# A change to a kernel

A Trainium2 kernel in raw Bass. Each change is traced through the code before it is run; then its result is given, and at the end why.

## The inputs

The reference program's inputs, by name, type and shape:

~~~text
L0_attn_hidden_states: float32 [2, 1024, 256]
L0_attn_Wx: float32 [128, 256]
L0_attn_bx: float32 [128]
L0_attn_Wz: float32 [512, 256]
L0_attn_bz: float32 [512]
L0_attn_conv_w: float32 [512, 1, 4]
L0_attn_conv_b: float32 [512]
L0_attn_WB: float32 [128, 256]
L0_attn_WC: float32 [512, 256]
L0_attn_Wdt_down: float32 [128, 256]
L0_attn_Wdt: float32 [512, 128]
L0_attn_bdt: float32 [512]
L0_attn_A_log: float32 [512, 16]
L0_attn_D: float32 [512]
L0_attn_Wout: float32 [256, 512]
L0_attn_bout: float32 [256]
L0_ffn_gate_kernel: float32 [256, 8]
L0_ffn_w0_kernel: float32 [8, 256, 512]
L0_ffn_w1_kernel: float32 [8, 256, 512]
L0_ffn_wo_kernel: float32 [8, 512, 256]
L0_c: float32 [2, 256]
L0_wmod: float32 [256, 1536]
~~~

## The kernel

This version passes the check below. Parts that the changes do not touch are left out, as marked.

~~~python
from contextlib import ExitStack
import numpy as np
import concourse.bass as bass
from concourse import mybir
F32 = mybir.dt.float32
BF16 = mybir.dt.bfloat16
U32 = mybir.dt.uint32
I32 = mybir.dt.int32
ALU = mybir.AluOpType
ACT = mybir.ActivationFunctionType
AX = mybir.AxisListType
P = 128
NB = 2
L = 1024
DM = 256
DIN = 512
DXB = 128
DS = 16
DC = 4
NE = 8
MLP = 512
T = NB * L
NT = T // P
NTB = L // P
KD = DM // P
CH = DIN // P
HF = 512
BLK = P // DS
# ... lines 29 to 31 left out
HB = P // (DIN // DXB) // DS
# ... lines 33 to 36 left out
NS = (2 * T - NE) // P + NE
EPS = 1e-5
XW = DM + 5
BX, CB, BDT, DD, BZ, CW, AL = 0, CH, 2 * CH, 3 * CH, 4 * CH, 5 * CH, 5 * CH + CH * DC
NCOL = AL + DIN // BLK
CI8, CIS, CYW, CTRI = P, P + NE, P + NE + NS, P + NE + NS + 2 * P - BLK
SPAIRS = (NS - 3) // 2
ZS = 3
assert NS % 2 and NS % ZS == 0
def adaln_mamba_moe(nc, x, cols, rows, consts, sels, cT, wmod, wx, wz, wB, wC, wdd, wdt, wout, gate, w0, w1, wo, out):
    ctx = ExitStack()
    with ctx:
        def sb(name, shape, dt=F32):
            return ctx.enter_context(nc.sbuf_tensor(name, shape, dt))
        def sem(name):
            return ctx.enter_context(nc.semaphore(name))
        xs_dram = nc.dram_tensor("expert_in_scratch", (NS * P, XW), F32, kind="Internal").ap()
        B_dram = nc.dram_tensor("B_parts_scratch", (NB * DXB, PARTS, L), BF16, kind="Internal").ap()
        A_dram = nc.dram_tensor("A_scratch", (DIN, DS), F32, kind="Internal").ap()
        C_dram = nc.dram_tensor("C_scratch", (NB * DIN, L), F32, kind="Internal").ap()
        PS = ctx.enter_context(nc.psum_tensor("PS", [P, 8, HF], F32))
        x_tok = sb("x_tok", [P, NT, DM])
        hT = sb("hT", [P, KD, T])
        uT = sb("uT", [P, NB * CH, L])
        col = sb("col", [P, NCOL])
        bdt2 = sb("bdt2", [P, CH])
        bx_rows = sb("bx_rows", [P, 1])
        acol = sb("acol", [P, CH, DS])
        negA = sb("negA", [P, NB, CH * DS])
        state_rows = sb("state_rows", [P, HB * DS])
        ident = sb("ident", [P, P])
        iota8 = sb("iota8", [P, NE])
        iota_s = sb("iota_s", [P, NS])
        tri_f = sb("tri_f", [P, P])
# ... lines 71 to 77 stand in the diff
        wz_sb = sb("wz_sb", [P, KD, DIN])
        wout_sb = sb("wout_sb", [P, CH, DM])
        w12 = sb("w12", [P, 4, NT])
        posu = sb("posu", [P, 2, NT], U32)
        etab = sb("etab", [P, NS], I32)
        ef = sb("ef", [P, NS])
        wsel = sb("wsel", [P, NS])
        wtab = sb("wtab", [P, NS])
        btab = sb("btab", [P, NS])
        ptab = sb("ptab", [P, NS], U32)
        nhalf = sb("nhalf", [P, NT])
        stat = sb("stat", [P, NT, 6])
        mv = sb("mv", [P, NT, 2])
        rstd = sb("rstd", [P, NT])
        Y = sb("Y", [P, NB * CH * L])
        POOL = 20 * 1024
        pool = sb("pool", [P, POOL])
# ... lines 95 to 104 left out
        xn = take(2 * 4 * DM).rearrange("p (r t n) -> p r t n", r=2, t=4)
# ... lines 106 to 109 left out
        gate_tmp = taps.rearrange("p r (b n) -> p r b n", b=NB)
        aturn = take(BLK * DS)[0:DIN // BLK]
        heads = take(HB * DS).rearrange("p (h s) -> p h s", h=HB)
        conv_by = take(CH * P).rearrange("p (c m) -> p c m", c=CH)
        cT_sb = take(KD * NB).rearrange("p (k n) -> p k n", k=KD)
        sc = take(KD * NB).rearrange("p (k n) -> p k n", k=KD)
        sc_wide = take(KD * NB * P).rearrange("p (k b n) -> p k b n", k=KD, b=NB)
        take = carve(pool, POOL)
        delta = take(NG * L).rearrange("p (g n) -> p g n", g=NG)
        wx_sb = take(KD * DXB).rearrange("p (k n) -> p k n", k=KD)
        w_conv = take(CH * P).rearrange("p (c m) -> p c m", c=CH)
        wB_sb = take(KD * DXB).rearrange("p (k n) -> p k n", k=KD)
        wC_sb = take(KD * DIN).rearrange("p (k n) -> p k n", k=KD)
        wdd_sb = take(KD * DXB).rearrange("p (k n) -> p k n", k=KD)
        wdt_sb = take(DIN)
# ... lines 125 to 129 left out
        wmod_sb = pool[:, POOL - KD * 6 * DM:POOL].rearrange("p (k n) -> p k n", k=KD)
# ... lines 131 to 141 left out
        w0_sb = take(NE * KD * MLP).rearrange("p (e k n) -> p e k n", e=NE, k=KD)
        w1_sb = take(NE * KD * MLP).rearrange("p (e k n) -> p e k n", e=NE, k=KD)
        v_st = take(2 * DIN).rearrange("p (r k n) -> p r k n", r=2, k=CH)
        x2n = take(2 * DM).rearrange("p (r n) -> p r n", r=2)
        x2m = take(2 * DM).rearrange("p (r n) -> p r n", r=2)
# ... lines 147 to 150 left out
        lgt = take(NT * NE).rearrange("p (t n) -> p t n", t=NT)
        oh = take(2 * NT * NE).rearrange("p (r t n) -> p r t n", r=2, t=NT)
        take = carve(Y, NB * CH * L)
        ohs = take(NT * NE, BF16)
        tri = take(P, BF16)
        ones = take(P, BF16)
        tots = take(NT * NE).rearrange("p (t n) -> p t n", t=NT)
        pre = take((NT + 1) * NE).rearrange("p (t n) -> p t n", t=NT + 1)
        cnt = take(NE)
        cnti = take(NE, I32)
        off = take(NE + 1)
        offr = take(NE)
        place = take(NT * NE).rearrange("p (t n) -> p t n", t=NT)
        ohp = take(2 * NT * NE).rearrange("p (r t n) -> p r t n", r=2, t=NT)
        posf = take(2 * NT).rearrange("p (r t) -> p r t", r=2)
        h2row = uT[:, :, :].rearrange("p c n -> p (c n)")[:, 0:NT * XW].rearrange("p (t n) -> p t n", t=NT)
        wo_sb = Y[:, :].rearrange("p (e k n) -> p e k n", e=NE, k=KM)
        take = carve(uT[:, :, :].rearrange("p c n -> p (c n)"), NB * CH * L)
        xg = take(2 * XW).rearrange("p (r n) -> p r n", r=2)
        xgT = take(2 * KD * P).rearrange("p (r k n) -> p r k n", r=2, k=KD)
        sil = take(2 * MLP).rearrange("p (r n) -> p r n", r=2)
        inter = take(2 * MLP).rearrange("p (r n) -> p r n", r=2)
# ... lines 173 to 179 stand in the diff
        stat_done, aggr_done, rstd_done = sem("stat_done"), sem("aggr_done"), sem("rstd_done")
        xn_done, turned, h_done = sem("xn_done"), sem("turned"), sem("h_done")
        six_mm, six_copied, x_mm, dt_mm, C_mm, C_copied = (sem(n) for n in ("six_mm", "six_copied", "x_mm", "dt_mm", "C_mm", "C_copied"))
        bx_in, heads_done, conv_by_done, w_conv_mm, w_conv_done = (
            sem(n) for n in ("bx_in", "heads_done", "conv_by_done", "w_conv_mm", "w_conv_done"))
        xpad_done, u_done, conv_mm, taps_in = sem("xpad_done"), sem("u_done"), sem("conv_mm"), [sem("taps_in0"), sem("taps_in1")]
        sp_abs, sp_exp, sp_w, sp_ln, sp_k, sp_sub, sp_min = (
            sem(n) for n in ("sp_abs", "sp_exp", "sp_w", "sp_ln", "sp_k", "sp_sub", "sp_min"))
        dt_free, delta_done, du_done = sem("dt_free"), sem("delta_done"), sem("du_done")
        B_hi, B_rest, B_mid, B_lo = (sem(n) for n in ("B_hi", "B_rest", "B_mid", "B_lo"))
        B_out, C_out = sem("B_out"), [sem("C_out0"), sem("C_out1")]
        a_over, b_over, c_over, passed = sem("a_over"), sem("b_over"), sem("c_over"), sem("passed")
        sel_done, stk_free = sem("sel_done"), sem("stk_free")
        stk_in, crep_in = [sem("stk_in0"), sem("stk_in1")], [sem(f"crep_in{h}") for h in range(RC)]
        brep_mm, exp_done, dbu_done, ud_done = sem("brep_mm"), sem("exp_done"), sem("dbu_done"), sem("ud_done")
        scan_done, prod_done, ysum_done, yev_done = sem("scan_done"), sem("prod_done"), sem("ysum_done"), sem("yev_done")
        d_done, zero_rows, xs_zeroed, z_mm, sz_done = (sem(n) for n in ("d_done", "zero_rows", "xs_zeroed", "z_mm", "sz_done"))
        v_done, o_mm, x2_step, aggr2_done, rstd2_done = (
            sem(n) for n in ("v_done", "o_mm", "x2_step", "aggr2_done", "rstd2_done"))
        m_step, kept, h2_mm, h2_done, g_mm = (sem(n) for n in ("m_step", "kept", "h2_mm", "h2_done", "g_mm"))
        route_step, count_mm, ex_done, max_done, index_done = (
            sem(n) for n in ("route_step", "count_mm", "ex_done", "max_done", "index_done"))
        w01_in, wo_in, sent, xg_in = sem("w01_in"), sem("wo_in"), sem("sent"), [sem("xg_in0"), sem("xg_in1")]
        xT_mm, xT_done, h0_mm, h01_mm, sil_done, inter_done = (sem(n) for n in ("xT_mm", "xT_done", "h0_mm", "h01_mm", "sil_done", "inter_done"))
        iT_mm, iT_done, oe_mm, yo_done = (sem(n) for n in ("iT_mm", "iT_done", "oe_mm", "yo_done"))
        x2_out, noted, meta_done, gsel_done, yo_free, added = (sem(n) for n in ("x2_out", "noted", "meta_done", "gsel_done", "yo_free", "added"))
        placed = sem("placed")
        def pair(bank):
            return PS[:, bank:bank + 2, :].rearrange("p a n -> p (a n)")
        ROUTE = dict(gap=5, picked=8, weights=14)
        x_dram = x.rearrange("(t p) n -> p t n", p=P)
        out_dram = out.rearrange("(t p) n -> p t n", p=P)
# ... lines 212 to 251 stand in the diff
                    sp.dma_start(C_dram[bass.ds(b * DIN + c * P, P), :], C_st[:, c % 2, :]).then_inc(C_out[c % 2], 16)
                def taps_of(c):
                    for k in range(DC):
                        sp.dma_start(taps[P // DC * k:P // DC * (k + 1), c % 2, :],
                                     x_pad[P // CH * c:P // CH * (c + 1), k:k + L]).then_inc(taps_in[c % 2], 16)
                sp.wait_ge(xpad_done, b + 1)
                for c in range(CH):
                    sp.wait_ge(conv_mm, b * CH + (c + 1))
                    taps_of(c)
                sp.wait_ge(B_lo, b + 1)
# ... lines 262 to 267 stand in the diff
            sp.sem_inc(stk_free, 1)
            sp.sem_inc(prod_done, RC)
            def B_of(g2, r):
                sp.dma_start(stk[0:PARTS * 32, r, :],
                             B_dram[bass.ds((g2 * 2 + r) * 32, 32), :, :].rearrange("i a n -> a i n")).then_inc(stk_in[r], 16)
            def C_of(g2, last):
                for r in range(2):
                    for k in range(DS):
                        sp.wait_ge(prod_done, g2 * (2 * DS) + (r * DS + k + 1))
                        sp.dma_start(crep[:, k % RC, :],
                                     C_dram.rearrange("(h s) n -> h s n", s=DS)[bass.ds((g2 * 2 + r) * HC, HC), k, :]
# ... lines 279 to 283 left out
            with sp.Fori(0, NG // 2 - 1) as g2:
# ... lines 285 to 287 left out
            for dst, src in ((w0_sb, w0), (w1_sb, w1)):
                for e in range(NE):
                    sp.dma_start(dst[:, e], src[e].rearrange("(k p) n -> p k n", p=P)).then_inc(w01_in, 16)
            sp.wait_ge(x2_step, 4 * NT)
            for t in range(4):
                sp.dma_start(out_dram[:, 4 * t:4 * t + 4, :], x_tok[:, 4 * t:4 * t + 4, :]).then_inc(x2_out, 16)
            sp.wait_ge(c_over, 4)
            for e in range(NE):
                sp.dma_start(wo_sb[:, e], wo[e].rearrange("(k p) n -> p k n", p=P)).then_inc(wo_in, 16)
            sp.wait_ge(sent, 16 * 2 * NT)
            def rows_in(slot, r):
                sp.dma_start(xg[:, r, :], xs_dram[bass.ds(slot * P, P), :]).then_inc(xg_in[r], 16)
            rows_in(0, 0)
            rows_in(1, 1)
            with sp.Fori(0, SPAIRS) as s2:
                for r in range(2):
                    sp.wait_ge(xT_mm, s2 * 2 + (r + 1))
                    sp.sem_inc(passed, 1)
                    sp.wait_ge(meta_done, s2 * 8 + 4 * (r + 1))
                    rows_in(s2 * 2 + (r + 2), r)
            sp.wait_ge(xT_mm, NS - 2)
            sp.wait_ge(meta_done, 4 * (NS - 2))
# ... lines 310 to 336 stand in the diff
                    pe.wait_ge(xn_done, b * 8 + (4 * j + 4))
                    pe.wait_ge(h_done, b * 4 + (2 * j + 2))
                    for k in range(KD):
# ... lines 340 to 346 stand in the diff
            pe.sem_inc(u_done, 2)
            pe.sem_inc(conv_mm, 2)
            with pe.Fori(0, NB) as b:
                def project(bank, k_chunks, w, rhs, done):
                    for half in range(2):
                        for k in range(k_chunks):
                            m = pe.matmul(PS[:, bank + half, :], w(k), rhs(k, half), start=k == 0, stop=k == k_chunks - 1)
                    m.then_inc(done, 1)
# ... lines 355 to 360 stand in the diff
                    pe.wait_ge(taps_in[c % 2], b * (64 * CH // 2) + (16 + 64 * (c // 2 + 1)))
                    pe.wait_ge(u_done, b * CH + (c + 1))
                    if c == 1:
                        pe.wait_ge(xpad_done, b + 1)
                    project(2 * (c % 2), 1, lambda k: w_conv[:, c, :],
                            lambda k, half: taps[:, c % 2, HF * half:HF * half + HF], conv_mm)
                def dd_of():
                    pe.wait_ge(C_copied, b * CH + 1)
                    project(6, KD, lambda k: wdd_sb[:, k, :], h_cols, six_mm)
                def B_of():
                    pe.wait_ge(six_copied, b * 2 + 1)
                    project(6, KD, lambda k: wB_sb[:, k, :], h_cols, six_mm)
                def dt_of(c):
                    pe.wait_ge(dt_free, b * CH + (c + 1))
                    project(4, 1, lambda k: wdt_sb[:, P * c:P * c + P],
# ... lines 376 to 381 stand in the diff
                    project(6, KD, lambda k: wC_sb[:, k, P * c:P * c + P], h_cols, C_mm)
                dd_of()
                x_of()
                pe.wait_ge(six_copied, b * 2 + 1)
                dt_of(0)
# ... lines 387 to 390 left out
                C_of(0)
                dt_of(2)
                C_of(1)
                conv(2)
                conv(3)
# ... lines 396 to 401 stand in the diff
                for c in range(CH):
                    pe.wait_ge(sz_done, b * CH + (c + 1))
                    project(2 * (c % 2), KD, lambda k: wz_sb[:, k, P * c:P * c + P],
                            lambda k, half: hT[:, k, bass.ds(b * L + half * HF, HF)], z_mm)
            pe.drain().then_inc(a_over, 1)
# ... lines 407 to 410 left out
            def front(g2, r, k):
# ... lines 412 to 415 left out
                for half in range(2):
                    m = pe.matmul(PS[:, 4 + half, :], sel[0:PARTS * 32, k, :], stk[0:PARTS * 32, r, HF * half:HF * half + HF],
# ... lines 418 to 422 left out
            def back(g2, r, k):
                if k == 0:
                    pe.wait_ge(yev_done, g2 * 2 + (r + 1))
                    pe.wait_ge(ud_done, g2 * 2 + (r + 1))
                    for half in range(2):
                        pe.matmul(PS[:, 6 + half, :], ident[:, :],
                                  uT[:, bass.ds(g2 * 2 + r, 1), HF * half:HF * half + HF].rearrange("p c n -> p (c n)"),
                                  start=True, stop=False)
                pe.wait_ge(prod_done, g2 * (2 * DS) + (r * DS + k + 1 + RC))
                for half in range(2):
                    m = pe.matmul(PS[:, 6 + half, :], ident[:, :], prod[:, k % RC, HF * half:HF * half + HF],
# ... lines 434 to 445 left out
            with pe.Fori(0, NG // 2 - 1) as g2:
# ... lines 447 to 450 left out
            with pe.Fori(0, NT // 2) as t:
                for j in range(2):
                    pe.wait_ge(v_done, t * 2 + (j + 1))
                    for k in range(CH):
                        m = pe.matmul(PS[:, j, 0:DM], v_st[:, j, k, :], wout_sb[:, k, :], start=k == 0, stop=k == CH - 1)
                    m.then_inc(o_mm, 1)
            pe.sem_inc(h2_done, 2)
            with pe.Fori(0, NT // 2) as t:
                for j in range(2):
                    pe.wait_ge(m_step, t * 4 + (2 * j + 2))
                    pe.wait_ge(h2_done, t * 2 + (j + 1))
                    for k in range(KD):
                        m = pe.transpose(PS[:, 2 + j, P * k:P * k + P], x2m[:, j, P * k:P * k + P], ident[:, :])
                    m.then_inc(h2_mm, 1)
                for j in range(2):
                    pe.wait_ge(h2_done, t * 2 + (j + 3))
                    for k in range(KD):
                        m = pe.matmul(PS[:, 4, bass.ds(t * (2 * NE) + j * NE, NE)], h2s[:, j, k, :], gate_sb[:, k, :],
# ... lines 469 to 471 left out
            pe.matmul(PS[:, 6, 0:NT * NE], tri, ohs, start=True, stop=True)
            pe.matmul(PS[:, 7, 0:NT * NE], ones, ohs, start=True, stop=True).then_inc(count_mm, 1)
            pe.drain().then_inc(c_over, 1)
            def turn(s2, r):
                pe.wait_ge(xg_in[r], s2 * 16 + 16)
                pe.wait_ge(xT_done, s2 * 2 + (r + 1))
                for k in range(KD):
                    m = pe.transpose(PS[:, 0, P * k:P * k + P], xg[:, r, P * k:P * k + P], ident[:, :])
                m.then_inc(xT_mm, 1)
            def expert_of(s2, r):
                return pe.value_load(etab[0:1, bass.ds(s2 * 2 + r, 1)], min_val=0, max_val=NE - 1)
            def hidden(s2, r):
# ... lines 484 to 486 left out
                for bank, w, ready in ((2 + 2 * r, w0_sb, h0_mm), (3 + 2 * r, w1_sb, h01_mm)):
                    for k in range(KD):
                        m = pe.matmul(PS[:, bank, :], xgT[:, r, k, :],
                                      w[:, bass.ds(e, 1), k, :].rearrange("p e n -> p (e n)"), start=k == 0, stop=k == KD - 1)
                    m.then_inc(ready, 1)
            def turn_inter(s2, r):
                pe.wait_ge(inter_done, s2 * 2 + (r + 3))
                pe.wait_ge(iT_done, s2 * 2 + (r + 1))
                for k in range(KM):
                    m = pe.transpose(PS[:, 1, P * k:P * k + P], inter[:, r, P * k:P * k + P], ident[:, :])
                m.then_inc(iT_mm, 1)
            def outward(s2, r):
# ... lines 499 to 501 left out
                for k in range(KM):
                    m = pe.matmul(PS[:, 6 + r, 0:DM], intT[:, r, k, :],
                                  wo_sb[:, bass.ds(e, 1), k, :].rearrange("p e n -> p (e n)"), start=k == 0, stop=k == KM - 1)
                m.then_inc(oe_mm, 1)
            pe.wait_ge(c_over, 4)
            pe.wait_ge(w01_in, 16 * 2 * NE)
            pe.wait_ge(wo_in, 16 * NE)
# ... lines 509 to 515 left out
            with pe.Fori(0, SPAIRS) as s2:
# ... lines 517 to 523 left out
            hidden(SPAIRS, 1)
            outward(SPAIRS, 0)
            turn_inter(SPAIRS, 1)
            hidden(SPAIRS + 1, 0)
            outward(SPAIRS, 1)
            turn_inter(SPAIRS + 1, 0)
# ... lines 530 to 540 stand in the diff
                    for k in range(KD):
                        act.activation(hT[:, k, bass.ds(b * L + j * HF, HF)], PS[:, 4 + 2 * j + k, :], ACT.Identity,
                                       bias=modc[:, k, bass.ds(b, 1)], scale=modc[:, KD + k, bass.ds(b, 1)]).then_inc(h_done, 1)
            act.wait_ge(zero_done, 2)
            act.wait_ge(bx_in, 16 * CH)
            with act.Fori(0, NB) as b:
                def padded():
# ... lines 548 to 550 left out
                    act.activation(x_pad[:, DC - 1:DC - 1 + L], pair(2), ACT.Identity, bias=bx_rows[:, :]).then_inc(xpad_done, 1)
                def silu_u(c):
                    act.wait_ge(conv_mm, b * CH + (c + 3))
                    act.activation(uT[:, bass.ds(b * CH + c, 1), :], pair(2 * (c % 2)).unsqueeze(1), ACT.Silu,
                                   bias=col[:, CB + c:CB + c + 1]).then_inc(u_done, 1)
                def softplus_in(c):
# ... lines 557 to 559 left out
                    act.activation(delta[:, bass.ds(b * CH + c, 1), :], pair(4).unsqueeze(1),
# ... lines 561 to 567 left out
                act.activation(dtd, pair(6), ACT.Copy).then_inc(six_copied, 1)
# ... lines 569 to 571 left out
                act.activation(B_parts[:, 0, :], B_st, ACT.Copy).then_inc(B_hi, 1)
                softplus_in(1)
                act.wait_ge(B_rest, b + 1)
                act.activation(B_parts[:, 1, :], B_st, ACT.Copy).then_inc(B_mid, 1)
# ... lines 576 to 588 left out
            act.wait_ge(sels_in, 16)
            for j in range(HB):
                act.activation(sel[0:PARTS * 32, :, (P // HB) * j:(P // HB) * j + P // HB],
                               state_rows[0:PARTS * 32, DS * j:DS * j + DS].unsqueeze(2).broadcast_to([PARTS * 32, DS, P // HB]),
                               ACT.Copy).then_inc(sel_done, 1)
            for r in range(2):
                act.wait_ge(C_out[r], 16 + 16 * NB * CH // 2)
            with act.Fori(0, NB) as b:
                for c in range(CH):
                    act.wait_ge(z_mm, b * CH + (c + 1))
                    act.activation(szT[:, bass.ds(b * CH + c, 1), :], pair(2 * (c % 2)), ACT.Silu,
                                   bias=col[:, BZ + c:BZ + c + 1]).then_inc(sz_done, 1)
# ... lines 601 to 604 left out
            def decays(g2, r, k):
                n = r * DS + k
                act.wait_ge(scan_done, g2 * (2 * DS) + (n + 1))
                act.activation(pair(2 * (k % 2)).unsqueeze(1),
                               delta[:, bass.ds(g2 * 2 + r, 1), :], ACT.Exp,
                               scale=decay[:, bass.ds(g2 * (2 * DS) + n, 1)]).then_inc(exp_done, 1)
            def leave(g2, r):
                act.wait_ge(ysum_done, g2 * (2 * DS) + ((r + 1) * DS + RC))
                act.sem_inc(passed, 1)
                act.activation(uT[:, bass.ds(g2 * 2 + r, 1), :], pair(6).unsqueeze(1),
                               ACT.Copy).then_inc(yev_done, 1)
            def skip(g2, r):
                chunk = uT[:, bass.ds(g2 * 2 + r, 1), :]
                act.wait_ge(du_done, g2 * 2 + (r + 1))
                act.activation(chunk, chunk, ACT.Copy, scale=Dcol[:, bass.ds(g2 * 2 + r, 1)]).then_inc(ud_done, 1)
# ... lines 620 to 627 left out
            with act.Fori(1, NG // 2) as g2:
# ... lines 629 to 633 left out
            with act.Fori(0, NT // 2) as t:
                for j in range(2):
                    act.wait_ge(h2_mm, t * 2 + (j + 3))
                    act.wait_ge(g_mm, t * 2 + (j + 1))
                    act.activation(h2s[:, j], PS[:, 2 + j, 0:DM].rearrange("p (k n) -> p k n", k=KD), ACT.Copy).then_inc(h2_done, 1)
# ... lines 639 to 641 left out
            def take_rows(s2, r):
                act.wait_ge(xT_mm, s2 * 2 + (r + 1))
                act.wait_ge(h01_mm, s2 * 2 + (r + 1))
                act.activation(xgT[:, r], PS[:, 0, 0:DM].rearrange("p (k n) -> p k n", k=KD),
                               ACT.Copy).then_inc(xT_done, 1)
            def silu_h(s2, r):
                act.wait_ge(h0_mm, s2 * 2 + (r + 1))
                act.wait_ge(inter_done, s2 * 2 + (r + 1))
                act.activation(sil[:, r, :], PS[:, 2 + 2 * r, :], ACT.Silu).then_inc(sil_done, 1)
# ... lines 651 to 655 left out
            with act.Fori(0, SPAIRS) as s2:
                for r in range(2):
                    take_rows(s2 + 1, r)
                    silu_h(s2 + r, 1 - r)
            take_rows(SPAIRS + 1, 0)
            silu_h(SPAIRS, 1)
# ... lines 662 to 680 stand in the diff
            dve.tensor_scalar(zrow[:, :].rearrange("p (n c) -> p n c", c=XW)[:, :, DM],
                              since[:, :].broadcast_to([P, ZS]), float(1 - P), None, ALU.add).then_inc(zero_rows, 1)
            dve.wait_ge(zero_rows, 3)
            dve.tensor_scalar(since[:, :], since[:, :], float(T + 1 - P), None, ALU.add).then_inc(zero_rows, 1)
            for b in range(NB):
# ... lines 686 to 722 stand in the diff
                    dve.wait_ge(sp_exp, b * CH + (c + 1))
                    dve.tensor_scalar(spw[:, c % 2, :], spa[:, c % 2, :], 1.0, None, ALU.add).then_inc(sp_w, 1)
                def rounding(c):
                    dve.wait_ge(sp_ln, b * CH + (c + 1))
                    dve.scalar_tensor_tensor(spw[:, c % 2, :], spw[:, c % 2, :], -1.0, spa[:, c % 2, :],
                                             ALU.add, ALU.subtract).then_inc(sp_k, 1)
                def delta_of(c):
# ... lines 730 to 733 left out
                    chunk = delta[:, bass.ds(b * CH + c, 1), :]
                    dve.tensor_tensor(chunk, spl[:, c % 2:c % 2 + 1, :], chunk, ALU.add).then_inc(delta_done, 1)
# ... lines 736 to 763 left out
            dve.tensor_scalar(negA[:, :, :], negA[:, :, :], -1.0, None, ALU.mult).then_inc(col_done, 1)
            dve.drain().then_inc(a_over, 1)
            dve.wait_ge(a_over, 4)
            def drive(g2, r, k):
# ... lines 768 to 772 left out
                dve.tensor_tensor(dbu[:, k % 2, :], pair(4), du[:, r, :], ALU.mult).then_inc(dbu_done, 1)
            def scan(g2, r, k):
# ... lines 775 to 778 left out
                dve.tensor_tensor_scan(hst[:, k % 2, :], pair(2 * (k % 2)), dbu[:, k % 2, :], 0.0,
                                       ALU.mult, ALU.add).then_inc(scan_done, 1)
            with dve.Fori(0, NG // 2) as g2:
# ... lines 782 to 792 left out
            with dve.Fori(0, NB) as b:
                def gated(t, j):
                    def tokens(a):
                        return a[:, bass.ds(b, 1), :, bass.ds(t * (2 * P) + j * P, P)].rearrange("p b c n -> p (b c) n")
                    dve.wait_ge(o_mm, b * NTB + t * 2 + (j + 1))
                    dve.tensor_tensor(v_st[:, j], tokens(y4), tokens(sz4), ALU.mult).then_inc(v_done, 1)
                def attended(t, j, following):
                    rows_j = x_tok[:, bass.ds(b * NTB + t * 2 + j, 1), :]
                    at = b * (4 * NTB) + t * 8 + 4 * j
                    dve.wait_ge(o_mm, b * NTB + t * 2 + (j + 3))
                    dve.tensor_tensor(x2n[:, j, :], PS[:, j, 0:DM], row[:, :], ALU.add).then_inc(x2_step, 1)
# ... lines 804 to 806 left out
                    dve.tensor_tensor(x2n[:, j:j + 1, :], x2n[:, j:j + 1, :], grow[:, bass.ds(b, 1), 0, :], ALU.mult).then_inc(x2_step, 1)
                    dve.wait_ge(x2_step, at + 2)
                    dve.tensor_tensor(rows_j, rows_j, x2n[:, j:j + 1, :], ALU.add).then_inc(x2_step, 1)
                    dve.wait_ge(x2_step, at + 3)
                    dve.sem_inc(passed, 1)
                    dve.bn_stats(stat[:, bass.ds(b * NTB + t * 2 + j, 1), :], rows_j).then_inc(x2_step, 1)
# ... lines 813 to 820 left out
            for t in range(NT):
                dve.bn_aggr(mv[:, t, :], stat[:, t, :]).then_inc(aggr2_done, 1)
# ... lines 823 to 825 left out
            with dve.Fori(0, NB) as b:
                with dve.Fori(0, NTB // 2) as t:
                    for j in range(2):
                        tile = b * NTB + t * 2 + j
                        row_j = slice(j, j + 1)
                        dve.scalar_tensor_tensor(x2n[:, row_j, :], x_tok[:, bass.ds(tile, 1), :], mv[:, bass.ds(tile, 1), 0],
                                                 grow[:, bass.ds(b, 1), 2, :], ALU.subtract, ALU.mult).then_inc(m_step, 1)
                        dve.wait_ge(m_step, b * (2 * NTB) + t * 4 + (2 * j + 1))
                        dve.wait_ge(h2_mm, b * NTB + t * 2 + (j + 1))
                        dve.wait_ge(kept, b * NTB + t * 2 + (j + 1))
                        dve.scalar_tensor_tensor(x2m[:, row_j, :], x2n[:, row_j, :], rstd[:, bass.ds(tile, 1)],
                                                 grow[:, bass.ds(b, 1), 3, :], ALU.mult, ALU.add).then_inc(m_step, 1)
# ... lines 838 to 902 left out
            for i in range(2):
                step(dve.tensor_tensor(ohp[:, i], oh[:, i], place, ALU.mult))
            settled()
            for i in range(2):
                step(dve.tensor_reduce(posf[:, i, :], ohp[:, i], AX.X, ALU.add))
# ... lines 908 to 912 left out
            def gate_h(s2, r):
# ... lines 914 to 916 left out
                dve.tensor_tensor(inter[:, r, :], sil[:, r, :], PS[:, 3 + 2 * r, :], ALU.mult).then_inc(inter_done, 1)
            def take_inter(s2, r):
                dve.wait_ge(iT_mm, s2 * 2 + (r + 3))
                dve.wait_ge(oe_mm, s2 * 2 + (r + 1))
                dve.tensor_copy(intT[:, r].rearrange("p k n -> p (k n)"), PS[:, 1, :]).then_inc(iT_done, 1)
            def noted_of(s2, r):
                slot = bass.ds(s2 * 2 + r, 1)
                dve.wait_ge(xg_in[r], s2 * 16 + 16)
                dve.tensor_scalar(wsel[:, slot], xg[:, r, DM + 2:DM + 3], ef[:, slot], xg[:, r, DM + 3:DM + 4],
                                  ALU.is_equal, ALU.mult).then_inc(meta_done, 1)
                dve.tensor_copy(btab[:, slot], xg[:, r, DM + 1:DM + 2]).then_inc(meta_done, 1)
                dve.tensor_scalar(ptab[:, slot], xg[:, r, DM:DM + 1], -1.0, float(T), ALU.mult, ALU.add).then_inc(meta_done, 1)
                dve.wait_ge(meta_done, s2 * 8 + (4 * r + 1))
                dve.tensor_tensor(wtab[:, slot], wsel[:, slot], xg[:, r, DM + 4:DM + 5], ALU.add).then_inc(meta_done, 1)
            def leave(s2, r):
                slot = bass.ds(s2 * 2 + r, 1)
                dve.wait_ge(meta_done, s2 * 8 + 4 * (r + 1))
                dve.wait_ge(yo_done, s2 * 2 + (r + 1))
                dve.scalar_tensor_tensor(gsel[:, r, :], grow[:, 1, 1, :], btab[:, slot], grow[:, 0, 1, :],
                                         ALU.mult, ALU.add).then_inc(gsel_done, 1)
# ... lines 937 to 939 left out
                dve.scalar_tensor_tensor(yo[:, r, :], PS[:, 6 + r, 0:DM], wtab[:, slot], gsel[:, r, :],
                                         ALU.mult, ALU.mult).then_inc(yo_done, 1)
            dve.tensor_tensor(grow[:, 1, 1, :], grow[:, 1, 1, :], grow[:, 0, 1, :], ALU.subtract).then_inc(noted, 1)
# ... lines 943 to 949 left out
            with dve.Fori(0, SPAIRS) as s2:
# ... lines 951 to 960 left out
            gate_h(SPAIRS + 1, 0)
            leave(SPAIRS, 1)
            take_inter(SPAIRS + 1, 0)
            leave(SPAIRS + 1, 0)
        @block.gpsimd
# ... lines 966 to 975 stand in the diff
                    gp.tensor_tensor(spl[:, c % 2, :], spl[:, c % 2, :], spw[:, c % 2, :], ALU.subtract).then_inc(sp_sub, 1)
                for c in range(CH):
                    corrected(c)
            gp.drain().then_inc(a_over, 1)
            gp.wait_ge(a_over, 4)
            def times_u(g2, r):
                gp.tensor_tensor(du[:, r:r + 1, :], delta[:, bass.ds(g2 * 2 + r, 1), :], uT[:, bass.ds(g2 * 2 + r, 1), :],
                                 ALU.mult).then_inc(du_done, 1)
            def weigh(g2, r, k):
# ... lines 985 to 988 left out
                gp.tensor_tensor(prod[:, k % RC, :], hst[:, k % 2, :], crep[:, k % RC, :], ALU.mult).then_inc(prod_done, 1)
# ... lines 990 to 998 left out
            with gp.Fori(0, NG // 2 - 1) as g2:
# ... lines 1000 to 1004 left out
            gp.tensor_scalar(rstd[:, :], mv[:, :, 1], EPS, None, ALU.add).then_inc(rstd2_done, 1)
            gp.wait_ge(rstd2_done, 1)
            gp.tensor_tensor(rstd[:, :], rstd[:, :], nhalf[:, :], ALU.pow).then_inc(rstd2_done, 1)
            gp.memset(h2row[:, 0:NTB, DM + 1], 0.0).then_inc(noted, 1)
            gp.memset(h2row[:, NTB:NT, DM + 1], 1.0)
            gp.tensor_scalar(h2row[:, :, DM], iota_s[:, 0:NT], float(-P), since[:, :], ALU.mult, ALU.add).then_inc(noted, 1)
            with gp.Fori(0, NT // 2) as t:
                for j in range(2):
                    gp.wait_ge(m_step, t * 4 + (2 * j + 2))
                    gp.sem_inc(passed, 1)
                    gp.tensor_copy(h2row[:, bass.ds(t * 2 + j, 1), 0:DM], x2m[:, j:j + 1, :]).then_inc(kept, 1)
# ... lines 1016 to 1018 left out
            gp.wait_ge(xs_zeroed, 16 * NS // ZS)
            for t in range(NT):
                for i in range(2):
                    gp.indirect_dma_start(out=xs_dram, out_offset=bass.IndirectOffsetOnAxis(ap=posu[:, i, t:t + 1], axis=0),
# ... lines 1023 to 1025 left out
            for slot in range(NS):
# ... lines 1027 to 1030 left out
                gp.indirect_dma_start(out=out, out_offset=bass.IndirectOffsetOnAxis(ap=ptab[:, slot:slot + 1], axis=0),
                                      in_=yo[:, slot % 2, :], in_offset=None, bounds_check=T - 1, oob_is_err=False,
                                      compute_op=ALU.add).then_inc(added, 16)
            gp.wait_ge(added, 16 * NS)
def kernel(**inputs):
# ... lines 1036 to 1047 left out
    cols = _np.concatenate([by_channel(repeated(at["bx"])), by_channel(at["conv_b"]), by_channel(at["bdt"]),
# ... lines 1049 to 1051 left out
    consts = _np.zeros((P, CTRI + P), _np.float32)
# ... lines 1053 to 1078 left out
~~~

## The check

Each version is built for the chip and then run in the instruction-level simulator with its race detector on. The run must end, and the outputs must be finite and agree with the reference within bounds. A version can fail by a data race, a semaphore race, a deadlock, NaN or inf, wrong values, a read of memory that it has not written, or a refusal by the build. The simulator fills memory that was never written with NaN and refuses most reads of bytes that still belong to an earlier tile.

## Change 1, to the kernel above

~~~diff
--- before.py
+++ after.py
@@ -71,7 +71,7 @@
         zrow = sb("zrow", [P, ZS * XW])
         since = sb("since", [P, 1])
         Dcol = sb("Dcol", [P, NB * CH])
-        modc = sb("modc", [P, 6 * KD, NB])
+        modc = sb("modc", [P, 2 * KD, NB])
         grow = sb("grow", [P, NB, 4, DM])
         row = sb("row", [P, DM])
         gate_sb = sb("gate_sb", [P, KD, NE])
@@ -173,7 +173,8 @@
         intT = take(2 * MLP).rearrange("p (r k n) -> p r k n", r=2, k=KM)
         yo = take(2 * DM).rearrange("p (r n) -> p r n", r=2)
         gsel = take(2 * DM).rearrange("p (r n) -> p r n", r=2)
-        x_in, small_in, w_in, sels_in = sem("x_in"), sem("small_in"), sem("w_in"), sem("sels_in")
+        x_in, small_in, w_in, sels_in = [sem(f"x_in{q}") for q in range(4)], sem("small_in"), sem("w_in"), sem("sels_in")
+        cT_in, wmod_in, ident_in, wa_in, wC_in = (sem(n) for n in ("cT_in", "wmod_in", "ident_in", "wa_in", "wC_in"))
         silu_c, c_wide, mod_mm, mod_step = sem("silu_c"), sem("c_wide"), sem("mod_mm"), sem("mod_step")
         col_done, zero_done, nhalf_done = sem("col_done"), sem("zero_done"), sem("nhalf_done")
         acol_mm, acol_turned, acol_out, acol_in = (sem(n) for n in ("acol_mm", "acol_turned", "acol_out", "acol_in"))
@@ -212,40 +213,32 @@
         block = ctx.enter_context(nc.Block())
         @block.sync
         def _(sp):
-            sp.dma_start(x_tok[:, :, :], x_dram).then_inc(x_in, 16)
-            sp.dma_start(cT_sb, cT.rearrange("(k p) n -> p k n", p=P)).then_inc(small_in, 16)
-            sp.dma_start(wmod_sb, wmod.rearrange("(k p) n -> p k n", p=P)).then_inc(small_in, 16)
-            sp.dma_start(ident[:, :], consts[:, 0:P]).then_inc(small_in, 16)
-            sp.dma_start(iota8[:, :], consts[:, CI8:CI8 + NE]).then_inc(small_in, 16)
-            sp.dma_start(iota_s[:, :], consts[:, CIS:CIS + NS]).then_inc(small_in, 16)
-            sp.dma_start(tri_f[:, :], consts[:, CTRI:CTRI + P]).then_inc(small_in, 16)
-            sp.dma_start(col[:, :], cols).then_inc(small_in, 16)
-            for k in range(KD):
-                sp.dma_start(wx_sb[:, k, :], wx[P * k:P * k + P, :].rearrange("p (h i s) -> p h i s", i=DIN // DXB, s=DS)[:, :, 0, :]
-                             ).then_inc(w_in, 16)
-            for c in range(CH):
-                sp.dma_start(bx_rows[HB * DS * c:HB * DS * c + HB * DS, :],
-                             cols[:, BX + c:BX + c + 1].rearrange("(h i s) n -> h i s n", h=HB, s=DS)[:, 0],
-                             allow_slow_non_contiguous=True).then_inc(bx_in, 16)
-            for dst, src in ((wdd_sb, wdd), (wB_sb, wB), (wC_sb, wC), (wz_sb[:, :, :], wz),
-                             (wout_sb[:, :, :], wout), (gate_sb[:, :, :], gate)):
+            wmod_rows = wmod.rearrange("(k p) n -> p k n", p=P)
+            def x_rows(q):
+                sp.dma_start(x_tok[:, 4 * q:4 * q + 4, :], x_dram[:, 4 * q:4 * q + 4, :]).then_inc(x_in[q], 16)
+            sp.dma_start(wmod_sb[:, :, 0:2 * DM], wmod_rows[:, :, 0:2 * DM]).then_inc(wmod_in, 16)
+            x_rows(0)
+            x_rows(1)
+            sp.dma_start(wmod_sb[:, :, 2 * DM:6 * DM], wmod_rows[:, :, 2 * DM:6 * DM]).then_inc(wmod_in, 16)
+            x_rows(2)
+            x_rows(3)
+            for dst, src in ((wdd_sb, wdd), (wB_sb, wB)):
+                sp.dma_start(dst, src.rearrange("(k p) n -> p k n", p=P)).then_inc(wa_in, 16)
+            sp.dma_start(wdt_sb, wdt).then_inc(wa_in, 16)
+            sp.dma_start(wC_sb, wC.rearrange("(k p) n -> p k n", p=P)).then_inc(wC_in, 16)
+            for dst, src in ((wz_sb[:, :, :], wz), (wout_sb[:, :, :], wout), (gate_sb[:, :, :], gate)):
                 sp.dma_start(dst, src.rearrange("(k p) n -> p k n", p=P)).then_inc(w_in, 16)
-            sp.dma_start(wdt_sb, wdt).then_inc(w_in, 16)
             sp.dma_start(row[:, :], rows).then_inc(w_in, 16)
             sp.wait_ge(acol_turned, 1)
             sp.dma_start(A_dram.rearrange("(n k) s -> n (k s)", k=BLK), aturn).then_inc(acol_out, 16)
             sp.dma_start(state_rows[0:PARTS * 32, :], sels.rearrange("p (j m) -> p j m", j=4)[:, :, 0:BLK]).then_inc(sels_in, 16)
-            sp.wait_ge(zero_rows, 4)
             sp.wait_ge(acol_out, 16)
             sp.dma_start(acol[:, :, :], A_dram.rearrange("(c p) s -> p c s", p=P)).then_inc(acol_in, 16)
-            for i in range(NS // ZS):
-                sp.dma_start(xs_dram[ZS * P * i:ZS * P * i + ZS * P, :].rearrange("(n p) c -> p n c", p=P),
-                             zrow[:, :].rearrange("p (n c) -> p n c", c=XW)).then_inc(xs_zeroed, 16)
             for r in range(2):
                 sp.sem_inc(C_out[r], 16)
                 sp.sem_inc(taps_in[r], 16)
             sp.sem_inc(B_out, 16)
-            sp.wait_ge(mod_step, 9)
+            sp.wait_ge(mod_step, 8)
             with sp.Fori(0, NB) as b:
                 def C_to_dram(c):
                     sp.wait_ge(C_copied, b * CH + (c + 2))
@@ -262,6 +255,10 @@
                 sp.dma_start(B_dram[bass.ds(b * DXB, P), :, :], B_parts).then_inc(B_out, 16)
                 for c in range(CH):
                     C_to_dram(c)
+            sp.wait_ge(zero_rows, 4)
+            for i in range(NS // ZS):
+                sp.dma_start(xs_dram[ZS * P * i:ZS * P * i + ZS * P, :].rearrange("(n p) c -> p n c", p=P),
+                             zrow[:, :].rearrange("p (n c) -> p n c", c=XW)).then_inc(xs_zeroed, 16)
             for landed, n in [(B_out, NB)] + [(o, NB * CH // 2) for o in C_out]:
                 sp.wait_ge(landed, 16 * (1 + n))
             sp.wait_ge(a_over, 4)
@@ -310,27 +307,31 @@
             rows_in(NS - 1, 0)
         @block.tensor
         def _(pe):
-            pe.wait_ge(small_in, 16 * 7)
-            pe.transpose(PS[0:DIN // BLK, 7, 0:P], col[:, AL:NCOL], ident[:, :]).then_inc(acol_mm, 1)
+            pe.wait_ge(wmod_in, 16)
             pe.wait_ge(silu_c, 1)
-            pe.wait_ge(c_wide, KD * NB)
-            for j in range(6 * KD):
+            for j in range(2 * KD):
                 for k in range(KD):
                     m = pe.matmul(PS[:, 0, NB * j:NB * j + NB], wmod_sb[:, k, P * j:P * j + P], sc[:, k, :],
                                   start=k == 0, stop=k == KD - 1)
+            m.then_inc(mod_mm, 1)
+            pe.wait_ge(ident_in, 16)
+            pe.wait_ge(small_in, 16 * 4)
+            pe.transpose(PS[0:DIN // BLK, 1, 0:P], col[:, AL:NCOL], ident[:, :]).then_inc(acol_mm, 1)
+            pe.wait_ge(conv_by_done, 1)
+            for c in range(CH):
+                m = pe.transpose(PS[:, 2, P * c:P * c + P], conv_by[:, c, :], ident[:, :])
+            m.then_inc(w_conv_mm, 1)
+            pe.wait_ge(wmod_in, 32)
+            pe.wait_ge(c_wide, KD * NB)
+            pe.wait_ge(mod_step, 1)
+            pe.wait_ge(acol_turned, 1)
+            pe.wait_ge(w_conv_done, 1)
             for b in range(NB):
                 for i, which in enumerate((2, 5, 4, 3)):
                     for k in range(KD):
-                        m = pe.matmul(PS[:, 1 + 2 * b + i // 2, DM * (i % 2):DM * (i % 2) + DM], sc_wide[:, k, b, :],
+                        m = pe.matmul(PS[:, 2 * b + i // 2, DM * (i % 2):DM * (i % 2) + DM], sc_wide[:, k, b, :],
                                       wmod_sb[:, k, DM * which:DM * which + DM], start=k == 0, stop=k == KD - 1)
             m.then_inc(mod_mm, 1)
-            pe.wait_ge(conv_by_done, 1)
-            for c in range(CH):
-                m = pe.transpose(PS[:, 6, P * c:P * c + P], conv_by[:, c, :], ident[:, :])
-            m.then_inc(w_conv_mm, 1)
-            pe.wait_ge(mod_step, 4)
-            pe.wait_ge(acol_turned, 1)
-            pe.wait_ge(w_conv_done, 1)
             pe.sem_inc(h_done, 4)
             with pe.Fori(0, NB) as b:
                 for j in range(2):
@@ -340,7 +341,7 @@
                         for t in range(4):
                             m = pe.transpose(PS[:, 4 + 2 * j + k, P * t:P * t + P], xn[:, j, t, P * k:P * k + P], ident[:, :])
                     m.then_inc(turned, 1)
-            pe.wait_ge(w_in, 16 * 10)
+            pe.wait_ge(wa_in, 16 * 5)
             pe.wait_ge(h_done, 4 + 2 * 4)
             pe.sem_inc(C_copied, 1)
             pe.sem_inc(dt_free, 1)
@@ -355,6 +356,7 @@
                 def h_cols(k, half):
                     return hT[:, k, bass.ds(b * L + half * HF, HF)]
                 def x_of():
+                    pe.wait_ge(mod_step, 3)
                     pe.wait_ge(u_done, b * CH + 2)
                     project(2, KD, lambda k: wx_sb[:, k, :], h_cols, x_mm)
                 def conv(c):
@@ -376,6 +378,7 @@
                             lambda k, half: dtd[:, HF * half:HF * half + HF], dt_mm)
                 def C_of(c):
                     if c == 0:
+                        pe.wait_ge(wC_in, 16)
                         pe.wait_ge(six_copied, b * 2 + 2)
                     else:
                         pe.wait_ge(C_copied, b * CH + (c + 1))
@@ -396,6 +399,7 @@
                 dt_of(3)
                 C_of(2)
                 C_of(3)
+            pe.wait_ge(w_in, 16 * 4)
             pe.wait_ge(u_done, 2 + NB * CH)
             pe.sem_inc(sz_done, 2)
             with pe.Fori(0, NB) as b:
@@ -530,11 +534,24 @@
             outward(SPAIRS + 1, 0)
         @block.scalar
         def _(act):
-            act.wait_ge(small_in, 16 * 7)
+            act.dma_start(cT_sb, cT.rearrange("(k p) n -> p k n", p=P)).then_inc(cT_in, 16)
+            act.dma_start(ident[:, :], consts[:, 0:P]).then_inc(ident_in, 16)
+            act.dma_start(col[:, :], cols).then_inc(small_in, 16)
+            act.dma_start(tri_f[:, :], consts[:, CTRI:CTRI + P]).then_inc(small_in, 16)
+            act.dma_start(iota8[:, :], consts[:, CI8:CI8 + NE]).then_inc(small_in, 16)
+            act.dma_start(iota_s[:, :], consts[:, CIS:CIS + NS]).then_inc(small_in, 16)
+            act.wait_ge(cT_in, 16)
             act.activation(sc, cT_sb, ACT.Silu).then_inc(silu_c, 1)
+            for k in range(KD):
+                act.dma_start(wx_sb[:, k, :], wx[P * k:P * k + P, :].rearrange("p (h i s) -> p h i s", i=DIN // DXB, s=DS)[:, :, 0, :]
+                              ).then_inc(wa_in, 16)
+            for c in range(CH):
+                act.dma_start(bx_rows[HB * DS * c:HB * DS * c + HB * DS, :],
+                              cols[:, BX + c:BX + c + 1].rearrange("(h i s) n -> h i s n", h=HB, s=DS)[:, 0],
+                              allow_slow_non_contiguous=True).then_inc(bx_in, 16)
             act.wait_ge(w_conv_mm, 1)
-            act.activation(w_conv, PS[:, 6, :].rearrange("p (c m) -> p c m", c=CH), ACT.Copy).then_inc(w_conv_done, 1)
-            act.wait_ge(mod_step, 3)
+            act.activation(w_conv, PS[:, 2, :].rearrange("p (c m) -> p c m", c=CH), ACT.Copy).then_inc(w_conv_done, 1)
+            act.wait_ge(mod_step, 2)
             with act.Fori(0, NB) as b:
                 for j in range(2):
                     act.wait_ge(turned, b * 2 + (j + 1 + 2))
@@ -662,19 +679,20 @@
             silu_h(SPAIRS + 1, 0)
         @block.vector
         def _(dve):
-            dve.wait_ge(small_in, 16 * 7)
+            dve.wait_ge(ident_in, 16)
             dve.wait_ge(silu_c, 1)
             for k in range(KD):
                 for b in range(NB):
                     dve.tensor_scalar(sc_wide[:, k, b, :], ident[:, :], 0.0, sc[:, k, b:b + 1], ALU.mult, ALU.add).then_inc(c_wide, 1)
             dve.tensor_reduce(heads, ident[:, :].rearrange("p (h i s) -> p h s i", h=HB, s=DS), AX.X, ALU.add).then_inc(heads_done, 1)
             dve.wait_ge(heads_done, 1)
+            dve.wait_ge(small_in, 16 * 4)
             dve.tensor_tensor(conv_by.rearrange("p c (k r) -> p (c k) r", k=DC),
                               heads.rearrange("p h s -> p (h s)").unsqueeze(1).broadcast_to([P, CH * DC, HB * DS]),
                               col[:, CW:CW + CH * DC].unsqueeze(2).broadcast_to([P, CH * DC, HB * DS]), ALU.mult).then_inc(conv_by_done, 1)
             dve.wait_ge(acol_mm, 1)
             dve.tensor_copy(aturn.rearrange("n (k s) -> n k s", k=BLK),
-                            PS[0:DIN // BLK, 7, 0:P].rearrange("n (s k) -> n k s", k=BLK)).then_inc(acol_turned, 1)
+                            PS[0:DIN // BLK, 1, 0:P].rearrange("n (s k) -> n k s", k=BLK)).then_inc(acol_turned, 1)
             dve.memset(zrow[:, :], 0.0).then_inc(zero_rows, 1)
             dve.tensor_reduce(since[:, :], tri_f[:, :], AX.X, ALU.add).then_inc(zero_rows, 1)
             dve.wait_ge(zero_rows, 2)
@@ -686,37 +704,41 @@
                 dve.tensor_copy(Dcol[:, CH * b:CH * b + CH], col[:, DD:DD + CH]).then_inc(d_done, 1)
             dve.memset(x_pad[:, 0:DC - 1], 0.0).then_inc(zero_done, 1)
             dve.tensor_scalar(bdt2[:, :], col[:, BDT:BDT + CH], 2.0, None, ALU.mult).then_inc(zero_done, 1)
-            dve.wait_ge(x_in, 16)
-            with dve.Fori(0, NT) as t:
-                dve.bn_stats(stat[:, bass.ds(t, 1), :], x_tok[:, bass.ds(t, 1), :]).then_inc(stat_done, 1)
-            dve.wait_ge(stat_done, NT)
-            for t in range(NT):
-                dve.bn_aggr(mv[:, t, :], stat[:, t, :]).then_inc(aggr_done, 1)
+            def stats_of(b):
+                for q in range(2 * b, 2 * b + 2):
+                    dve.wait_ge(x_in[q], 16)
+                    for t in range(4 * q, 4 * q + 4):
+                        dve.bn_stats(stat[:, t, :], x_tok[:, t, :]).then_inc(stat_done, 1)
+                for t in range(NTB * b, NTB * b + NTB):
+                    dve.wait_ge(stat_done, t + 1)
+                    dve.bn_aggr(mv[:, t, :], stat[:, t, :]).then_inc(aggr_done, 1)
+            stats_of(0)
             dve.wait_ge(mod_mm, 1)
-            dve.tensor_copy(modc[:, :, :], PS[:, 0, 0:6 * KD * NB].rearrange("p (j b) -> p j b", b=NB)).then_inc(mod_step, 1)
+            dve.tensor_copy(modc[:, :, :], PS[:, 0, 0:2 * KD * NB].rearrange("p (j b) -> p j b", b=NB)).then_inc(mod_step, 1)
             dve.wait_ge(mod_step, 1)
-            for n, j in ((1, KD), (2, 4 * KD)):
-                dve.tensor_scalar(modc[:, j:j + KD, :], modc[:, j:j + KD, :], 1.0, None, ALU.add).then_inc(mod_step, 1)
-            dve.tensor_copy(grow[:, :, :, :].rearrange("p b i n -> p (b i n)"),
-                            PS[:, 1:5, :].rearrange("p a n -> p (a n)")).then_inc(mod_step, 1)
-            dve.wait_ge(mod_step, 4)
-            gates = grow[:, :, 0:2, :].rearrange("p b i n -> p b (i n)")
-            dve.tensor_scalar(grow[:, :, 2, :], grow[:, :, 2, :], 1.0, None, ALU.add).then_inc(mod_step, 1)
-            dve.tensor_scalar(gate_tmp[:, 0], gates, 0.0, 2.0, ALU.is_ge, ALU.mult).then_inc(mod_step, 1)
-            dve.scalar_tensor_tensor(gate_tmp[:, 1], gates, -1.0, gates, ALU.mult, ALU.max).then_inc(mod_step, 1)
-            dve.wait_ge(mod_step, 7)
-            dve.tensor_scalar(gate_tmp[:, 1], gate_tmp[:, 1], 0.25, None, ALU.max).then_inc(mod_step, 1)
-            dve.wait_ge(mod_step, 8)
-            dve.scalar_tensor_tensor(gates, gate_tmp[:, 0], -1.0, gate_tmp[:, 1], ALU.add, ALU.mult).then_inc(mod_step, 1)
-            dve.wait_ge(rstd_done, 2)
+            dve.tensor_scalar(modc[:, KD:2 * KD, :], modc[:, KD:2 * KD, :], 1.0, None, ALU.add).then_inc(mod_step, 1)
+            stats_of(1)
             dve.sem_inc(turned, 2)
             with dve.Fori(0, NB) as b:
+                dve.wait_ge(rstd_done, b * 2 + 2)
                 for j in range(2):
                     dve.wait_ge(turned, b * 2 + (j + 1))
                     for t in range(4):
                         at = b * NTB + (4 * j + t)
                         dve.tensor_scalar(xn[:, j, t:t + 1, :], x_tok[:, bass.ds(at, 1), :], mv[:, bass.ds(at, 1), 0],
                                           rstd[:, bass.ds(at, 1)], ALU.subtract, ALU.mult).then_inc(xn_done, 1)
+            dve.wait_ge(mod_mm, 2)
+            dve.tensor_copy(grow[:, :, :, :].rearrange("p b i n -> p (b i n)"),
+                            PS[:, 0:4, :].rearrange("p a n -> p (a n)")).then_inc(mod_step, 1)
+            dve.wait_ge(mod_step, 3)
+            gates = grow[:, :, 0:2, :].rearrange("p b i n -> p b (i n)")
+            dve.tensor_scalar(grow[:, :, 2, :], grow[:, :, 2, :], 1.0, None, ALU.add).then_inc(mod_step, 1)
+            dve.tensor_scalar(gate_tmp[:, 0], gates, 0.0, 2.0, ALU.is_ge, ALU.mult).then_inc(mod_step, 1)
+            dve.scalar_tensor_tensor(gate_tmp[:, 1], gates, -1.0, gates, ALU.mult, ALU.max).then_inc(mod_step, 1)
+            dve.wait_ge(mod_step, 6)
+            dve.tensor_scalar(gate_tmp[:, 1], gate_tmp[:, 1], 0.25, None, ALU.max).then_inc(mod_step, 1)
+            dve.wait_ge(mod_step, 7)
+            dve.scalar_tensor_tensor(gates, gate_tmp[:, 0], -1.0, gate_tmp[:, 1], ALU.add, ALU.mult).then_inc(mod_step, 1)
             dve.sem_inc(sp_min, 2)
             with dve.Fori(0, NB) as b:
                 def one_plus(c):
@@ -966,10 +988,12 @@
         def _(gp):
             gp.memset(nhalf[:, :], -0.5).then_inc(nhalf_done, 1)
             gp.wait_ge(nhalf_done, 1)
-            gp.wait_ge(aggr_done, NT)
-            gp.tensor_scalar(rstd[:, :], mv[:, :, 1], EPS, None, ALU.add).then_inc(rstd_done, 1)
-            gp.wait_ge(rstd_done, 1)
-            gp.tensor_tensor(rstd[:, :], rstd[:, :], nhalf[:, :], ALU.pow).then_inc(rstd_done, 1)
+            for b in range(NB):
+                half = slice(NTB * b, NTB * b + NTB)
+                gp.wait_ge(aggr_done, NTB * b + NTB)
+                gp.tensor_scalar(rstd[:, half], mv[:, half, 1], EPS, None, ALU.add).then_inc(rstd_done, 1)
+                gp.wait_ge(rstd_done, 2 * b + 1)
+                gp.tensor_tensor(rstd[:, half], rstd[:, half], nhalf[:, half], ALU.pow).then_inc(rstd_done, 1)
             with gp.Fori(0, NB) as b:
                 def corrected(c):
                     gp.wait_ge(sp_k, b * CH + (c + 1))
~~~

### Trace

1. The hunks, in the diff's order.
- `modc` shrinks to `[P, 4, 2]`.
- `x_in` becomes four semaphores. `cT_in`, `wmod_in`, `ident_in`, `wa_in` and `wC_in` are new.
- SP: `wmod` arrives in two DMAs, both on `wmod_in`; `x_tok` arrives in four. Weights split over `wa_in`, `wC_in` and `w_in`; the zeroing of `xs_dram` moves after the `b` loop; the `mod_step` wait becomes 8.
- PE: only 2*KD column products go to bank 0, the `A` turn to bank 1, the conv weights to bank 2, and the row products to banks 0 to 3. New waits in `x_of`, in `C_of` and before the z projection.
- ACT issues six small DMAs, the `wx` pair and the `bx_rows` DMAs, and reads bank 2.
- DVE: `stats_of(b)` by halves, `modc` in two steps, the `grow` work after the `xn` loop.
- GpSimd: `rstd` by halves.

2. Is anything read from the dropped `modc` columns? The printed readers use `modc[:, k]` and `modc[:, KD + k]` with k in 0..1, so the highest index is 3, inside 4. The copy takes `PS[:, 0, 0:8]`, which matches j in 0..3 with NB = 2. Closed.

3. Do the split x loads cover their readers? Quarter q writes tiles 4q..4q+3. `stats_of(0)` waits `x_in[0]` and `x_in[1]` for tiles 0..7; `stats_of(1)` waits the other two for 8..15. Each semaphore has one DMA, so 16 means landed. `bn_aggr` of tile t waits `stat_done` t+1, and the DVE queue increments in order: tile 0 at 1, tile 7 at 8, tile 15 at 16. It holds.

4. GpSimd waits `aggr_done` 8 and then 16; its `rstd_done` runs 1, 2, 3, 4 with waits at 1 and 3. DVE waits 2 and 4 before normalising each half. All these increments come from one engine, and each second step waits for its first. The `mv` half is covered through `aggr_done`. Sound.

5. Counting `mod_step`: `modc` copy 1, add 2, `grow` copy 3, `grow` add 4, sign 5, magnitude 6, the 0.25 floor 7, product 8. DVE waits 1, 3, 6 and 7 before the dependent steps; ACT waits 2 before `modc`; SP waits 8 before `taps`, which `gate_tmp` aliases. Every number fits.

6. PSUM banks. Bank 0 receives the `modc` products, read by DVE; PE rewrites it only after `mod_step` 1. Bank 1 is read by DVE before `acol_turned`, and bank 2 by ACT before `w_conv_done`; PE waits on both before the row products. DVE then copies banks 0 to 3 at `mod_mm` 2. `x_of` writes banks 2 and 3 only after `mod_step` 3, and `conv`, which uses 0 to 3, depends on the `x_of` output through `xpad_done` and the taps. `dd_of` and `dt_of` use banks 4 to 7. No bank conflict is seen.

7. Is there a cycle? PE waits `conv_by_done`, which DVE reaches from `ident_in` and `small_in` alone; DVE then waits `acol_mm`, which PE has already issued. ACT waits `w_conv_mm`, then `mod_step` 2, both reached without it. DVE's `xn` waits on `turned` start at 2, so the first two pass; the third needs PE, which has passed the row products, needing only `wmod_in` 32, `c_wide` 4, `mod_step` 1 and the two evacuations. The `grow` copy follows the last `xn`, and `x_of` waits for it after `dd_of`. No engine waits on its own later work.

8. Small loads. `small_in` gets `col`, `tri_f`, `iota8` and `iota_s`: four DMAs, waited at 64, the whole total. `wa_in` gets `wdd`, `wB`, `wdt` and two `wx` pieces: five, waited at 80 by PE. `w_in` gets `wz`, `wout`, `gate` and `row`: four, waited at 64. `cT_in`, `ident_in` and `wC_in` have one each. Totals on a shared semaphore cannot be met early, even over two queues. ACT's removed `small_in` wait is covered for `col` through PE's `small_in` wait and `w_conv_mm`.

9. `wmod_in` is different. SP issues `wmod_sb[:, :, 0:2 * DM]` with `then_inc(wmod_in, 16)`, two x quarters, and then `wmod_sb[:, :, 2 * DM:6 * DM]` with `then_inc(wmod_in, 16)`. SP makes no wait between them. PE first does `pe.wait_ge(wmod_in, 16)` and reads columns 0..511 in the products with j = 0..3 (P*j up to 384+128).

10. Can 16 be reached without the first DMA having landed? Each DMA spreads over up to 16 engines, each adding 1. Say 15 engines have finished the first DMA and one lags; an engine that has gone on to finish its share of the second adds the sixteenth, and PE reads a part of `wmod_sb` still in flight. The Trainium skill's DMA page says that two DMAs in flight on one semaphore let the earlier wait pass through the later one's completions, and that completion is not FIFO per issuing engine. Issue order on SP therefore does not close it.

11. Does another wait close it? PE's next wait is `silu_c` 1, which comes from ACT after `cT_in`; it says nothing of `wmod`. The second transfer is not held by any PE progress either. The later wait for 32 is the total and is sound, but it stands after the reads. So the first wait can be met by increments of either DMA. The data read behind it is thereby also unordered, though the fault sits in the semaphore.

12. The remaining move: `xs_dram` zeroing waits `zero_rows` 4 and the scatter waits all `xs_zeroed` increments, so lateness is harmless. `zrow` is its own tensor. Nothing else opens.

13. Forecast: the counts, banks and waits elsewhere hold up. The single fault is the wait for 16 on `wmod_in` with two unordered DMAs posting to it, a property of the printed code on every schedule, so a semaphore race is expected to be reported first, ahead of any stale weight value.

Verdict before the run: it fails with a semaphore race (chance of passing: 10 in 100).

### Result

The version failed with a semaphore race.

~~~text
SemaphoreRace: PE (I-622) waits for semaphore $108 wmod_in >= 16, which can be met by SP (I-52) (incremented it to 16) and also by SP (I-55) (incremented it to 32): on hardware the wait may pass after either.
~~~

## Trying a fix

Steps 9 to 11 found this fault. The message's I-52 and I-55 are SP's two `wmod_sb` loads, which bring `wmod_in` to 16 and 32; I-622 is PE's wait for 16. The repair must give the second load its own semaphore and wait for 16.

~~~diff
--- before.py
+++ after.py
@@ -175,5 +175,6 @@
         gsel = take(2 * DM).rearrange("p (r n) -> p r n", r=2)
         x_in, small_in, w_in, sels_in = [sem(f"x_in{q}") for q in range(4)], sem("small_in"), sem("w_in"), sem("sels_in")
-        cT_in, wmod_in, ident_in, wa_in, wC_in = (sem(n) for n in ("cT_in", "wmod_in", "ident_in", "wa_in", "wC_in"))
+        cT_in, wmod_in, wmod_rest_in, ident_in, wa_in, wC_in = (
+            sem(n) for n in ("cT_in", "wmod_in", "wmod_rest_in", "ident_in", "wa_in", "wC_in"))
         silu_c, c_wide, mod_mm, mod_step = sem("silu_c"), sem("c_wide"), sem("mod_mm"), sem("mod_step")
         col_done, zero_done, nhalf_done = sem("col_done"), sem("zero_done"), sem("nhalf_done")
@@ -220,5 +221,5 @@
             x_rows(0)
             x_rows(1)
-            sp.dma_start(wmod_sb[:, :, 2 * DM:6 * DM], wmod_rows[:, :, 2 * DM:6 * DM]).then_inc(wmod_in, 16)
+            sp.dma_start(wmod_sb[:, :, 2 * DM:6 * DM], wmod_rows[:, :, 2 * DM:6 * DM]).then_inc(wmod_rest_in, 16)
             x_rows(2)
             x_rows(3)
@@ -322,5 +323,5 @@
                 m = pe.transpose(PS[:, 2, P * c:P * c + P], conv_by[:, c, :], ident[:, :])
             m.then_inc(w_conv_mm, 1)
-            pe.wait_ge(wmod_in, 32)
+            pe.wait_ge(wmod_rest_in, 16)
             pe.wait_ge(c_wide, KD * NB)
             pe.wait_ge(mod_step, 1)
~~~

Each of the two semaphores now receives one DMA, so 16 on either is its whole total. PE has waited for both before the row products, which read only columns from 2 * DM on. The patch adds one semaphore and no new order that could close a cycle. The other split loads are waited for at their totals. What remains is a second fault behind this one, likely in an alias among left-out lines, and that risk looks small. Chance of passing: 86 in 100.

The patched version passed the check.

The run confirms that with one DMA per semaphore the race is gone and that no second fault stood behind it in this check; the patched version was not run on a chip. The patch cures the fault: both waits are now whole totals, and the early column products and the overlap of the loads are kept. The forecast's "likely in an alias among left-out lines" was a guess, and no such fault showed. A semaphore of its own is not the only repair, so "must" said too much: a wait on SP for `wmod_in` 16 before the second load, or a first wait on PE for 32, would also remove the race, but the one gives up the overlap of the two loads and the other the early start of the column products.

## Why change 1 failed

The deciding rule comes from the Trainium skill's DMA page: up to 16 engines each post +1 and finish independently, so where nothing orders two DMAs in flight on one semaphore, of the waits on it only one for their whole total shows that the data landed. Before the change `wmod` came in one DMA on `small_in`, and PE waited for the total, `16 * 7`.

A chip would be harmed too: the column products could read `wmod_sb` bytes that have not landed.

The trace in hindsight. The forecast was right. Steps 9 to 11 decided it, and they hold.

Step 7 has three slips. "`turned` start at 2": the DVE waits are `b * 2 + (j + 1)`, so 1, 2, 3, 4; it is the semaphore that `dve.sem_inc(turned, 2)` raises to 2. "from `ident_in` and `small_in` alone": DVE also passes `dve.wait_ge(silu_c, 1)` and `heads_done` first. "both reached without it": `w_conv_mm` and `mod_step` 2 both need `silu_c`, which ACT's own earlier Silu raises. None of these makes a cycle, since ACT issues the Silu before its later waits.

The pass of the patched version fits the trace's closing of the bank, `mod_step` and total-count doubts as far as the simulator goes.

To carry over. When one load is split so that its first part can be used early, check that no increment which a wait does not count can reach its semaphore early. Such an increment is safe when it is ordered after the wait, or after the increments that the wait counts; two DMAs in flight together are ordered in neither way, so a wait for only the first can be met by the second.
